# A change to a kernel

A Trainium2 kernel in raw Bass. Each change is traced through the code before it is run; then its result is given, and at the end why.

## The inputs

From the reference program:

~~~python
kernel_name = 'mk_metaformer_d1_conv_nhwc768_r4_41262d'
~~~

The reference program's inputs, by name, type and shape:

~~~text
x: float32 [4, 32, 32, 192]
L0_conv_Wq: float32 [192, 192]
L0_conv_bq: float32 [192]
L0_conv_Wk: float32 [192, 192]
L0_conv_bk: float32 [192]
L0_conv_Wv: float32 [192, 192]
L0_conv_bv: float32 [192]
L0_conv_Wp: float32 [192, 192]
L0_conv_bp: float32 [192]
L0_conv_rel_h: float32 [63, 16]
L0_conv_rel_w: float32 [63, 16]
L0_ffn_w1: float32 [768, 192]
L0_ffn_b1: float32 [768]
L0_ffn_alpha_w1: float32 [768]
L0_ffn_alpha_a1: float32 [192]
L0_ffn_w2: float32 [192, 768]
L0_ffn_b2: float32 [192]
L0_ffn_alpha_w2: float32 [192]
L0_ffn_alpha_a2: float32 [768]
~~~

## The kernel

This version passes the check below. Parts that the changes do not touch are left out, as marked.

~~~python
from contextlib import ExitStack
import concourse.bass as bass
from concourse import mybir
F32 = mybir.dt.float32
F16 = mybir.dt.float16
BF16 = mybir.dt.bfloat16
ALU = mybir.AluOpType
ACT = mybir.ActivationFunctionType
AX_X = mybir.AxisListType.X
P = 128
BATCH, GRID, C = 4, 32, 192
SEQ = GRID * GRID
TOKENS = BATCH * SEQ
NH = 12
HD = C // NH
QUAD = 4
# ... lines 17 to 21 left out
GROUP = 512
TILES = GROUP // P
GROUPS = TOKENS // GROUP
HID = 768
HT = HID // P
KT = SEQ // P
SLOT = 32
BLK = GRID // 2
MAGIC = 1.5 * 2.0 ** 23
QN, QP = -8.0, 7.0
def need(eng, sem, value):
    if not isinstance(value, int) or value > 0:
        eng.wait_ge(sem, value)
class Group:
    def __init__(self, it, s):
        self.it, self.s, self.n = it, s, it * 2 + s
        self.first = isinstance(it, int) and self.n == 0
        self.last = isinstance(it, int) and self.n == GROUPS - 1
    def after(self, k):
        return Group(self.it + (self.s + k) // 2, (self.s + k) % 2)
FIRST, LAST = Group(0, 0), Group(GROUPS // 2 - 1, 1)
def each_group(eng, emit):
    for s in range(2):
        emit(Group(0, s))
    with eng.Fori(1, GROUPS // 2 - 1) as it:
# ... lines 47 to 50 left out
class Phase:
# ... lines 52 to 60 left out
    def ps(self, name, shape, dt):
        return self.stack.enter_context(self.nc.psum_tensor(f"{self.name}_{name}", shape, dt))
# ... lines 63 to 76 left out
class Operands(Keep):
# ... lines 78 to 81 left out
    A_AT, B_AT, MAX_ROW = 4 * HD, 4 * HD + 2 * BLK, 4 * HD + 2 * BLK + 2 * (BLK - 1)
    N_LOADS = 4 + 4 + 1 + 2 * (4 + 5)
    assert MAX_ROW == P - 2
    def __init__(self, nc, stack, kept, qk_dram, v_dram, bias_dram):
        super().__init__(nc, stack, "op")
        self.qk_dram, self.v_dram, self.bias_dram = qk_dram, v_dram, bias_dram
        self.mix_q = [kept] + [self.sb(f"mix_q{i}", [P, self.VARIANTS, QUAD, SEQ], F16) for i in (1, 2)]
        self.mix_k = [self.sb(f"mix_k{i}", [P, QUAD, SEQ], F16) for i in range(3)]
        self.v_u = [self.sb(f"v_u{i}", [P, KT, QUAD, SLOT], F32) for i in range(3)]
        self.ident = self.sb("ident", [P, P], F32)
        self.sum_pick = self.sb("sum_pick", [P, QUAD], F32)
        self.consts, self.const_step, self.hot_out = self.sem("consts"), self.sem("const_step"), self.sem("hot_out")
        self.loaded = [self.sem(f"loaded{i}") for i in range(3)]
        early, late = (m[:, :, :, :].rearrange("p v j t -> p (v j t)") for m in self.mix_q[1:])
# ... lines 96 to 99 left out
        self.parts_area = late[:, 0:12 * GROUP]
        self.spare = late[:, 4 * tokens:].bitcast(F32)
        self.last_stored = self.sem("last_stored")
    def make_consts(self, pool, hot_a, hot_b, ones):
        consts, const_step, sum_pick = self.consts, self.const_step, self.sum_pick
        make_identity(pool, self.ident, const_step, consts)
        pool.memset(sum_pick[:, :], 0.0).then_inc(const_step, 1)
# ... lines 107 to 110 left out
        pool.affine_select(out=sum_pick[:, :], in_=sum_pick[:, :], compare_op=ALU.not_equal, fill=1.0, base=-HD,
# ... lines 112 to 115 left out
        for upper in (0, 2 * block):
            marks.append((hot_a, upper, block, cols))
            marks.append((hot_a, upper + block, block, rows))
            marks.append((hot_b, upper + block, block, cols))
        marks += [(hot_b, 2 * block, block, rows), (hot_b, 0, P, rows), (hot_b, P, P, rows)]
        for tile, at, n, pattern in marks:
            keys = tile[:, at:at + n].rearrange("p (r c) -> p r c", c=BLK)
# ... lines 123 to 125 left out
        for i in range(3):
            for part in range(2):
                for at, hot, n in ((self.A_AT + part * BLK, hot_a, BLK), (self.B_AT + part * (BLK - 1), hot_b, BLK - 1)):
                    pool.dma_start(self.mix_k[i][at:at + n, :, :], hot[0:n, :].unsqueeze(1).to_broadcast([n, QUAD, SEQ])).then_inc(self.hot_out, 16)
            pool.dma_start(self.mix_k[i][self.MAX_ROW:P, :, :], ones[:, :].unsqueeze(1).to_broadcast([2, QUAD, SEQ])).then_inc(self.hot_out, 16)
        pool.wait_ge(self.hot_out, 16 * 15)
        pool.nop().then_inc(consts, 1)
    def load_qkv(self, sp, image, i):
# ... lines 134 to 137 left out
        for r, part in enumerate((0, 0, 1, 1)):
            src = q_or_k(0, part).unsqueeze(1).to_broadcast([HD, self.VARIANTS, QUAD * SEQ])
            sp.dma_start(self.mix_q[i][r * HD:(r + 1) * HD, :, :, :].rearrange("p v j t -> p v (j t)"), src).then_inc(self.loaded[i], 16)
# ... lines 141 to 144 left out
    def load_bias(self, sp, u, i):
# ... lines 146 to 148 left out
        for part in range(2):
            for at, n, fill in ((self.A_AT + part * BLK, BLK, a_parts), (self.B_AT + part * (BLK - 1), BLK - 1, b_parts)):
                for variant, t, first in fill:
                    src = self.bias_dram[bass.ds(u, 1), part, t, first * QUAD:(first + n) * QUAD, :]
                    src = src.rearrange("u (r j) q -> (u r) (j q)", j=QUAD)
                    if fill is a_parts and variant == 3:
                        sp.dma_start(self.mix_q[i][at:at + n, 3:5, :, :].rearrange("p v j t -> p v (j t)"),
                                     src.unsqueeze(1).to_broadcast([n, 2, QUAD * SEQ])).then_inc(self.loaded[i], 16)
                        continue
                    sp.dma_start(self.mix_q[i][at:at + n, variant, :, :].rearrange("p j t -> p (j t)"), src).then_inc(self.loaded[i], 16)
class FfnInputs(Keep):
    N_PARAMS = 3 + NH
    def __init__(self, nc, stack, area, x, wp, bp, b1, b2, att_dram):
# ... lines 162 to 165 left out
        area, x_len, att_len = area[:, :, :, :].bitcast(F32).rearrange("p v j t -> p (v j t)"), TILES * C, NQUAD * GROUP
        self.x_in = [area[:, s * x_len:(s + 1) * x_len].rearrange("p (t c) -> p t c", c=C) for s in range(2)]
        self.att = [area[:, 2 * x_len + s * att_len:2 * x_len + (s + 1) * att_len].rearrange("p (g t) -> p g t", t=GROUP) for s in range(2)]
# ... lines 169 to 187 left out
class RelTables(Keep):
# ... lines 189 to 206 left out
    def make(self, dve):
        own, own2 = self.own, self.own2
        dve.wait_ge(self.mask_step, 2)
        dve.tensor_reduce(own[:, :], own2[:, :, :].rearrange("p a j -> p j a"), AX_X, ALU.add).then_inc(self.own_made, 1)
        dve.wait_ge(self.rel_in, 16 * 4)
        dve.wait_ge(self.own_made, 1)
        for t in range(2):
            for head in range(QUAD):
                dve.tensor_scalar(self.rel[t][:, :, head], self.rel_rows[t][:, :], own[:, head:head + 1], None, ALU.mult)
def phase_project(nc, x, wq, bq, wk, bk, wv, bv, tables, ops, qk_dram, v_dram):
    with Phase(nc, "pr") as ph:
        ident = ph.sb("ident", [P, P], F32)
# ... lines 219 to 227 left out
        x_t = [ph.sb(f"x_t{s}", [HALF, 2, GROUP], F32) for s in range(2)]
# ... lines 229 to 232 left out
        early = ops.mix_q[0][:, :, :, :].bitcast(F32).rearrange("p v j t -> p (v j t)")
        full = [early[:, s * 3 * GROUP:(s + 1) * 3 * GROUP].rearrange("p (c t) -> p c t", c=3) for s in range(2)]
        parts = [ops.parts_area[:, s * 6 * GROUP:(s + 1) * 6 * GROUP].rearrange("p (c h t) -> p c h t", c=3, h=2) for s in range(2)]
        v_st = [ph.sb(f"v_st{s}", [P, TILES, NH, SLOT], F32) for s in range(2)]
        t_ps = ph.ps("t_ps", [P, 2, GROUP], F32)
        qk_ps = [ph.ps(f"qk_ps{c}", [P, GROUP], F32) for c in range(3)]
        v_ps = ph.ps("v_ps", [P, TILES, 256], F32)
# ... lines 240 to 251 left out
        def _(sp):
# ... lines 253 to 258 left out
            for w, b, at in ((wq, bq, 0), (wk, bk, QC)):
                sp.dma_start(w_qk[:, :, 2, at:at + QC], w[:, P:C].rearrange("(h p) c -> p h c", h=2)).then_inc(weights_in, 16)
                sp.dma_start(b_qk[at:at + QC, 2:3], b[P:C].rearrange("(p o) -> p o", o=1)).then_inc(weights_in, 16)
# ... lines 262 to 266 left out
            def emit(g):
                if not (g.last or g.after(1).last):
                    sp.wait_ge(xn_done, g.n + 1)
                    load(g.after(2))
                image = g.it
                for c in range(3):
                    sp.wait_ge(hi_done, g.n * 3 + c + 1)
                    sp.wait_ge(lo_done, g.n * 3 + c + 1)
                    dst = qk_dram[bass.ds(image, 1), c, :, :, g.s * GROUP:(g.s + 1) * GROUP]
                    sp.dma_start(dst.rearrange("b h r t -> (b r) h t"), parts[g.s][:, c, :, :]).then_inc(stored[g.s], 16)
                    for half, quad in (((0, 0), (1, 1)), (), ((0, 2),))[c]:
                        for part in range(2):
                            sp.dma_start(ops.q_parts[quad][part * QC:(part + 1) * QC, bass.ds(image, 1), g.s * GROUP:(g.s + 1) * GROUP],
# ... lines 280 to 287 left out
        def _(pool):
            make_identity(pool, ident, zeroed, ident_made)
# ... lines 290 to 299 left out
            def emit(g):
                if not g.last:
                    inverse_std(g.after(1))
# ... lines 303 to 308 left out
        def _(dve):
            def normalise(g):
# ... lines 311 to 322 left out
                dve.tensor_tensor(r1, r0, r0, ALU.mult).then_inc(newton, 1)
                dve.wait_ge(newton, g.n * 3 + 1)
                dve.scalar_tensor_tensor(out=r2, in0=r1, scalar=-0.5, in1=var_eps[g.s][:, :], op0=ALU.mult, op1=ALU.mult).then_inc(newton, 1)
                dve.wait_ge(newton, g.n * 3 + 2)
                dve.scalar_tensor_tensor(out=r1, in0=r2, scalar=1.5, in1=r0, op0=ALU.add, op1=ALU.mult).then_inc(newton, 1)
                dve.wait_ge(newton, g.n * 3 + 3)
                need(dve, t_done, g.n - 1)
                for t in range(TILES):
                    last = dve.tensor_scalar(x_n[g.s][:, t, :], x_g[:, t, :], mv[:, t, 0:1], rs[:, 1, t:t + 1], ALU.subtract, ALU.mult)
# ... lines 332 to 341 left out
            def emit(g):
                if not g.last:
                    normalise(g.after(1))
                need(dve, lo_done, (g.n - 1) * 3)
                for c in range(3):
                    dve.wait_ge(qk_done, g.n * 3 + c + 1)
                    dve.tensor_scalar(full[g.s][:, c, :], qk_ps[c][:, :], b_qk[:, c:c + 1], s_qk[:, c:c + 1], ALU.add, ALU.mult).then_inc(f32_done, 1)
                dve.wait_ge(v_done, g.n + 1)
                need(dve, stored[g.s], g.it * (16 * per_group))
# ... lines 351 to 357 left out
        def _(act):
            def take_turned(g):
                act.wait_ge(t_done, g.n + 1)
                need(act, v_done, g.n - 1)
                act.activation(x_t[g.s][:, :, :], t_ps[0:HALF, :, :], ACT.Copy).then_inc(xt_ready, 1)
            take_turned(FIRST)
            def emit(g):
                need(act, stored[g.s], g.it * (16 * per_group))
                for c in range(3):
                    act.wait_ge(f32_done, g.n * 3 + c + 1)
                    act.activation(parts[g.s][:, c, 0, :], full[g.s][:, c, :], ACT.Copy).then_inc(hi_done, 1)
                    if c == 0 and not g.last:
                        take_turned(g.after(1))
            each_group(act, emit)
        @block.tensor
        def _(pe):
            def turn(g):
                pe.wait_ge(xn_done, g.n + 1)
                need(pe, xt_ready, g.n)
                for t in range(TILES):
                    for h in range(2):
                        last = pe.transpose(t_ps[0:HALF, h, t * P:(t + 1) * P], x_n[g.s][:, t, h * HALF:(h + 1) * HALF], ident[:, :])
# ... lines 380 to 383 left out
            def emit(g):
                pe.wait_ge(xt_ready, g.n + 1)
                for c in range(3):
                    need(pe, f32_done, (g.n - 1) * 3 + c + 1)
# ... lines 388 to 390 left out
                if not g.last:
                    turn(g.after(1))
                need(pe, v_out, g.n)
# ... lines 394 to 398 left out
def phase_rel_bias(nc, tables, bias_dram, ops, prepare):
    PER = 8
    RING = 3
    TURN_AFTER = 4
    with Phase(nc, "rb") as ph:
# ... lines 404 to 409 left out
        b_ps = [ph.ps(f"b_ps{i}", [P, PER, BATCH, GRID], F32) for i in range(RING)]
# ... lines 411 to 422 left out
        def _(pool):
            for c in range(2 * chunks):
                need(pool, tab_lo, c - 1)
# ... lines 426 to 434 left out
        @block.sync
        def _(sp):
            prep.load(sp)
            for i, (quad, t) in enumerate(work):
                sp.wait_ge(hi_done, (i + 1) * chunks)
                sp.wait_ge(lo_done, (i + 1) * chunks)
                for part in range(2):
                    dst = bias_dram.rearrange("(b g) h t r q -> g h t r b q", g=NQUAD)[quad, part, t]
                    sp.dma_start(dst, stage[i % 2][:, part, :, :]).then_inc(stored[i % 2], 16)
                if i == 3:
                    ops.load_qkv(sp, 0, 0)
                    sp.wait_ge(stored[1], 64)
                    sp.wait_ge(stored[0], 64)
                    ops.load_bias(sp, 0, 0)
            sp.wait_ge(stored[0], 32 * NQUAD)
        @block.tensor
        def _(pe):
            for i, (quad, t) in enumerate(work):
                q = q_parts[quad][:, :, :].rearrange("p b (R C r c) -> p b R C r c", R=2, C=2, r=BLK)
                for ch in range(chunks):
                    k = i * chunks + ch
                    if i < 2:
                        pe.wait_ge(tab_lo, k + 1)
                    need(pe, lo_done, k - RING + 1)
                    for j in range(PER):
                        at = ch * PER + j
                        rhs = q[:, :, at // BLK, :, at % BLK, :] if t == 0 else q[:, :, :, at // BLK, :, at % BLK]
                        for part in range(2):
                            last = pe.matmul(b_ps[k % RING][:, j, :, :], tab[t][:, part, GRID - 1 - at, :], rhs, start=(part == 0), stop=(part == 1))
                    last.then_inc(mm_done, 1)
                if i == TURN_AFTER:
                    prep.turn(pe, 0)
            prep.turn(pe, 1)
        def spots(i, t, ch):
            half, first = divmod(ch * PER, BLK)
            for other in range(2):
                places = []
                for part in range(2):
                    st = stage[i % 2][:, part, :, :].rearrange("p b (R C r c) -> p b R C r c", R=2, C=2, r=BLK)
                    if t == 0:
                        places.append(st[:, :, half, other, first:first + PER, :].rearrange("p b r c -> p r b c"))
                    else:
                        places.append(st[:, :, other, half, :, first:first + PER].rearrange("p b r c -> p c b r"))
                yield b_ps[(i * chunks + ch) % RING][:, :, :, other * BLK:(other + 1) * BLK], places[0], places[1]
        @block.scalar
        def _(act):
            for i, (quad, t) in enumerate(work):
                if i < 2:
                    for c in range(i * chunks, (i + 1) * chunks):
                        act.wait_ge(diff_done, c + 1)
                        act.activation(table_part(c, 0), diff[c % 2][:, :, :, :].rearrange("p a r h -> p a (r h)"), ACT.Copy).then_inc(tab_hi, 1)
                need(act, stored[i % 2], 32 * (i // 2))
                for ch in range(chunks):
                    k = i * chunks + ch
                    act.wait_ge(mm_done, k + 1)
                    for value, hi, lo in spots(i, t, ch):
                        last = act.activation(hi, value, ACT.Copy)
                    last.then_inc(hi_done, 1)
        @block.vector
        def _(dve):
            for i, (quad, t) in enumerate(work):
                if i < 2:
                    for c in range(i * chunks, (i + 1) * chunks):
                        dve.wait_ge(tab_hi, c + 1)
                        dve.tensor_tensor(table_part(c, 1), diff[c % 2][:, :, :, :].rearrange("p a r h -> p a (r h)"), table_part(c, 0),
                                          ALU.subtract).then_inc(tab_lo, 1)
                for ch in range(chunks):
                    k = i * chunks + ch
                    dve.wait_ge(hi_done, k + 1)
                    for value, hi, lo in spots(i, t, ch):
                        last = dve.tensor_tensor(lo, value, hi, ALU.subtract)
                    last.then_inc(lo_done, 1)
                if i == 0:
                    prep.scales(dve)
                if i == TURN_AFTER:
                    prep.finish(dve, 0)
            prep.finish(dve, 1)
def phase_attention(nc, ops, ffn_in, out_dram):
    STEPS = 2 * KT
    LAG = 2
# ... lines 515 to 520 stand in the diff
        consts, loaded, N_LOADS = ops.consts, ops.loaded, ops.N_LOADS
        probs = [ph.sb(f"probs{i}", [P, QUAD, GROUP], F32) for i in range(PRING)]
        piece_max = ph.sb("piece_max", [P, PIECES], F32)
        row_max = ph.sb("row_max", [P, QUAD * KT], F32)
        neg_max = ph.sb("neg_max", [QUAD * KT, 2, P], F16)
        o_sb = [ph.sb(f"o_sb{i}", [P, GROUP], F32) for i in range(2)]
        inv = ph.sb("inv", [P, TILES * QUAD], F32)
# ... lines 528 to 536 stand in the diff
        piece_done, reduced = ph.sem("piece_done"), ph.sem("reduced")
        max_done, max_turned, neg_hi, neg_done = (ph.sem(n) for n in ("max_done", "max_turned", "neg_hi", "neg_done"))
        o_out, sums_done, inv_done, wide_done, spread_done, norm_done = (
            ph.sem(n) for n in ("o_out", "sums_done", "inv_done", "wide_done", "spread_done", "norm_done"))
        o_stored = [ph.sem(f"o_stored{i}") for i in range(2)]
        block = ph.block()
        class Unit:
            def __init__(self, u, image, static):
                self.u, self.image, self.buf = u, image, static % 3
                self.quad = static % NQUAD
                self.turn = image
                self.first, self.last = isinstance(u, int) and u == 0, isinstance(u, int) and u == UNITS - 1
            def after(self, k):
                static = self.buf + k
                return Unit(self.u + k, self.image + static // 3, static)
        def each_unit(eng, emit):
            emit(Unit(0, 0, 0))
            with eng.Fori(0, 3) as r:
                for k in range(1, 4):
                    emit(Unit(r * 3 + k, r + k // 3, k))
            for u in (UNITS - 2, UNITS - 1):
# ... lines 558 to 569 stand in the diff
        @block.sync
        def _(sp):
            def load(unit):
                ops.load_qkv(sp, unit.image, unit.buf)
                ops.load_bias(sp, unit.u, unit.buf)
            def load_max(unit):
                sp.wait_ge(neg_done, unit.u + 1)
                mix = mix_q[unit.buf]
                for part in range(2):
                    sp.dma_start(mix[MAX_ROW + part:MAX_ROW + part + 1, 0, :, :].rearrange("o j (t p) -> o (j t) p", p=P),
                                 neg_max[:, part, :]).then_inc(max_loaded[unit.buf], 16)
                sp.wait_ge(max_loaded[unit.buf], (unit.turn + 1) * 32)
                sp.dma_start(mix[MAX_ROW:P, 1:ops.VARIANTS, :, :].rearrange("h v j t -> h v (j t)"),
                             mix[MAX_ROW:P, 0:1, :, :].rearrange("h v j t -> h v (j t)").to_broadcast([2, ops.VARIANTS - 1, QUAD * SEQ])
                             ).then_inc(max_spread[unit.buf], 16)
            def store(unit, half):
                sp.wait_ge(norm_done, unit.u * 2 + half + 1)
                dst = out_dram[bass.ds(unit.image * 2 + half, 1), :, unit.quad, :].rearrange("n p t -> (n p) t")
                sp.dma_start(dst, o_n[half][:, :]).then_inc(o_stored[half], 16)
            ops.load_qkv(sp, 0, 1)
            sp.wait_ge(ops.last_stored, 32 * NQUAD)
            ops.load_bias(sp, 1, 1)
            ffn_in.load_wp(sp)
            load_max(Unit(0, 0, 0))
            def emit(unit):
                if not (isinstance(unit.u, int) and unit.u + 2 >= UNITS):
                    need(sp, pv_done, unit.u * STEPS)
                    load(unit.after(2))
                if not unit.first:
                    store(unit.after(-1), 1)
                store(unit, 0)
                if not unit.last:
                    load_max(unit.after(1))
            each_unit(sp, emit)
            sp.wait_ge(o_stored[0], 16 * UNITS)
            sp.wait_ge(o_stored[1], 16 * (UNITS - 1))
            ffn_in.load_biases(sp)
            ffn_in.load(sp, FIRST)
            ffn_in.load(sp, FIRST.after(1))
            store(Unit(UNITS - 1, BATCH - 1, UNITS - 1), 1)
            for half in range(2):
                sp.wait_ge(o_stored[half], 16 * UNITS)
        @block.tensor
# ... lines 613 to 628 stand in the diff
                step = unit.u * STEPS + n
                if j % 2 == 0:
                    need(pe, exp_done, step * 2 + pair - 1)
                keys, queries = slice(kt * P, (kt + 1) * P), slice(half * GROUP, (half + 1) * GROUP)
                last = pe.matmul(s_ps[pair][:, j % 2, :], mix_k[unit.buf][:, j, keys], mix_q[unit.buf][:, ops.VARIANT_OF[kt], j, queries],
                                 start=True, stop=True)
                if j % 2 == 1:
                    last.then_inc(scores_done, 1)
            def weigh(unit, n):
                half, at = divmod(n, KT)
                kt = TILE_ORDER[at]
                step = unit.u * STEPS + n
                pe.wait_ge(exp_done, step * 2 + 2)
                if at == 0:
                    need(pe, o_out, unit.u * 2 + half)
                for j in range(QUAD):
                    last = pe.matmul(o_ps[j * SLOT:(j + 1) * SLOT, :], v_u[unit.buf][:, kt, j, :], probs[n % PRING][:, j, :],
                                     start=(at == 0), stop=(at == KT - 1), tile_position=(0, j * SLOT))
                last.then_inc(pv_done, 1)
# ... lines 648 to 662 stand in the diff
            first = Unit(0, 0, 0)
            pe.wait_ge(loaded[0], 16 * N_LOADS)
            for i in range(PIECES):
                piece(first, i)
            turn(first)
            def emit(unit):
                nxt = unit.after(1)
                pe.wait_ge(max_loaded[unit.buf], (unit.turn + 1) * 32)
                if not unit.last:
                    pe.wait_ge(loaded[nxt.buf], (nxt.turn + 1) * (16 * N_LOADS))
                for n in range(STEPS):
                    if n == 2:
# ... lines 675 to 688 stand in the diff
                            sums(owner, half)
                        if owner and n == SPREAD_AT[1 - half]:
                            spread(owner, half)
                    if n == TURN_AT and not unit.last:
                        turn(nxt)
            each_unit(pe, emit)
            last = Unit(UNITS - 1, BATCH - 1, UNITS - 1)
            for n in range(STEPS - LAG, STEPS):
                weigh(last, n)
            sums(last, 1)
            spread(last, 1)
        @block.scalar
        def _(act):
            def exps(unit, n):
                step = unit.u * STEPS + n
                need(act, pv_done, step - PRING + 1)
                for pair in range(2):
                    act.wait_ge(scores_done, step * 2 + pair + 1)
                    act.activation(probs[n % PRING][:, 2 * pair:2 * pair + 2, :], s_ps[pair][:, :, :], ACT.Exp).then_inc(exp_done, 1)
            def take_out(unit, half):
                act.wait_ge(pv_done, unit.u * STEPS + (half + 1) * KT)
                need(act, norm_done, unit.u * 2 + half - 1)
                act.activation(o_sb[half][:, :], o_ps[:, :], ACT.Copy).then_inc(o_out, 1)
            def emit(unit):
                for n in range(STEPS):
                    exps(unit, n)
                    if n == O_AT[0] and not unit.first:
                        take_out(unit.after(-1), 1)
                    if n == O_AT[1]:
                        take_out(unit, 0)
            each_unit(act, emit)
            take_out(Unit(UNITS - 1, BATCH - 1, UNITS - 1), 1)
        @block.vector
# ... lines 722 to 728 stand in the diff
                halves = piece_max[:, :].rearrange("p (r k) -> p r k", k=2)
                dve.tensor_tensor(row_max[:, :], halves[:, :, 0], halves[:, :, 1], ALU.max).then_inc(max_done, 1)
            def negate(unit):
                dve.wait_ge(max_turned, unit.u + 1)
# ... lines 733 to 753 stand in the diff
            join_max(first)
            negate(first)
            def emit(unit):
                nxt = unit.after(1)
                for n in range(STEPS):
                    if not unit.last:
                        for i in pieces(n):
                            reduce_piece(nxt, i)
                        if n == MAX_AT:
                            join_max(nxt)
                    for half, owner in ((1, None if unit.first else unit.after(-1)), (0, unit)):
                        if owner and n == SUMS_AT[1 - half]:
                            invert(owner, half)
                        if owner and n == SPREAD_AT[1 - half]:
                            normalise(owner, half)
                    if n == TURN_AT and not unit.last:
                        negate(nxt)
            each_unit(dve, emit)
            last = Unit(UNITS - 1, BATCH - 1, UNITS - 1)
            invert(last, 1)
            normalise(last, 1)
class Weights:
    def __init__(self, stack, nc, w1, aw1, aa1, w2, aw2, aw2_cols, aa2):
        def sb(name, shape, dt):
            return stack.enter_context(nc.sbuf_tensor(f"wt_{name}", shape, dt))
        self.dram = (w1, aw1, aa1, w2, aw2, aw2_cols, aa2)
        self.w1_t = sb("w1_t", [HALF, 2, HID], BF16)
        self.w2_t = sb("w2_t", [P, HT, C], BF16)
        self.s1 = sb("s1", [P, HT], F32)
        self.s2_row = sb("s2_row", [P, C], F32)
        self.step = sb("step", [P, 6], F32)
        self.bound = sb("bound", [P, 4], F32)
        self.inv_a1, self.inv_a2 = self.step[:, 4:5], self.step[:, 5:6]
    def __call__(self, ph, ops):
        self.aw1_sb, self.inv_w1 = ph.sb("aw1_sb", [P, HT], F32), ph.sb("inv_w1", [P, HT], F32)
        self.aw2_sb, self.inv_w2 = ph.sb("aw2_sb", [HALF, 2], F32), ph.sb("inv_w2", [HALF, 2], F32)
        self.aa1_row, self.aa2_row = ops.spare[:, 2 * HID:2 * HID + C], ph.sb("aa2_row", [P, HID], F32)
        self.w1_f, self.w2_f = ph.sb("w1_f", [P, HT, C], F32), ops.spare[0:HALF, 0:2 * HID].rearrange("p (h c) -> p h c", h=2)
        wide1, wide2 = (v[:, :, :, :].bitcast(BF16).rearrange("p k h e -> p (k h e)") for v in ops.v_u[1:])
        self.w1_q = wide1[:, 0:HT * C].rearrange("p (t c) -> p t c", c=C)
        self.w2_q = wide2[0:HALF, 0:2 * HID].rearrange("p (h c) -> p h c", h=2)
        self.ident = ph.sb("ident", [P, P], BF16)
        self.w_ps = ph.ps("w_ps", [P, 2, 2 * GROUP], BF16)
        self.zeroed, self.ident_made, self.params_in, self.chained, self.turned, self.copied = (
            ph.sem(n) for n in ("zeroed", "ident_made", "params_in", "chained", "turned", "copied"))
        self.scaled, self.stepped, self.quantised = ph.sem("scaled"), ph.sem("stepped"), ph.sem("quantised")
        self.links = 0
        return self
    def pool(self, pool):
        make_identity(pool, self.ident, self.zeroed, self.ident_made)
    def load(self, sp):
        w1, aw1, aa1, w2, aw2, aw2_cols, aa2 = self.dram
        for dst, src in ((self.w1_f[:, :, :], w1.rearrange("(t p) c -> p t c", p=P)), (self.w2_f[:, :, :], w2.rearrange("(h p) c -> p h c", h=2)),
                         (self.aw1_sb[:, :], aw1), (self.aw2_sb[:, :], aw2_cols), (self.s2_row[:, :], aw2.partition_broadcast(P)),
                         (self.aa1_row[:, :], aa1.partition_broadcast(P)), (self.aa2_row[:, :], aa2.partition_broadcast(P))):
            sp.dma_start(dst, src).then_inc(self.params_in, 16)
    def chain(self, dve, ins):
        ins.then_inc(self.chained, 1)
        self.links += 1
        dve.wait_ge(self.chained, self.links)
    def scales(self, dve):
        step, link = self.step, lambda ins: self.chain(dve, ins)
        dve.wait_ge(self.params_in, 16 * 7)
        dve.reciprocal(self.inv_w1[:, :], self.aw1_sb[:, :]).then_inc(self.scaled, 1)
        dve.reciprocal(self.inv_w2[:, :], self.aw2_sb[:, :]).then_inc(self.scaled, 1)
        link(dve.tensor_reduce(step[:, 0:1], self.aa1_row[:, :], AX_X, ALU.add))
        link(dve.tensor_reduce(step[:, 1:2], self.aa2_row[:, :], AX_X, ALU.add))
        link(dve.tensor_scalar(step[:, 2:3], step[:, 0:1], 1.0 / C, None, ALU.mult))
        link(dve.tensor_scalar(step[:, 3:4], step[:, 1:2], 1.0 / HID, None, ALU.mult))
        link(dve.reciprocal(step[:, 4:6], step[:, 2:4]))
        link(dve.tensor_scalar(self.s1[:, :], self.aw1_sb[:, :], step[:, 2:3], None, ALU.mult))
        link(dve.tensor_scalar(self.s2_row[:, :], self.s2_row[:, :], step[:, 3:4], None, ALU.mult))
        for at, edge, limit, op in ((0, 10.0, QP, ALU.min), (1, -10.0, QN, ALU.max)):
            link(dve.tensor_scalar(self.bound[:, at:at + 1], self.inv_a2, edge, MAGIC, ALU.mult, ALU.add))
            link(dve.tensor_scalar(self.bound[:, 2 + at:3 + at], self.bound[:, at:at + 1], MAGIC + limit, None, op))
    def quantise(self, pool):
        pool.wait_ge(self.scaled, 2)
        w1 = [(self.w1_f[:, i, :], self.w1_q[:, i, :], self.inv_w1[:, i:i + 1]) for i in range(HT)]
        w2 = [(self.w2_f[:, i, :], self.w2_q[:, i, :], self.inv_w2[:, i:i + 1]) for i in range(2)]
        steps = 0
        for work in (w1, w2):
            for src, dst, inv in work:
                pool.tensor_scalar(src, src, inv, MAGIC, ALU.mult, ALU.add).then_inc(self.stepped, 1)
            steps += len(work)
            pool.wait_ge(self.stepped, steps)
            for src, dst, inv in work:
# ... lines 840 to 842 left out
            for src, dst, inv in work:
                last = pool.tensor_scalar(dst, src, -MAGIC, None, ALU.add)
            last.then_inc(self.quantised, 1)
    def turn(self, pe, which):
        pe.wait_ge(self.quantised, which + 1)
        if which == 0:
            pe.wait_ge(self.ident_made, 1)
            for h in range(2):
                for t in range(HT):
                    last = pe.transpose(self.w_ps[0:HALF, h, t * P:(t + 1) * P], self.w1_q[:, t, h * HALF:(h + 1) * HALF], self.ident[:, :])
        else:
            pe.wait_ge(self.copied, 1)
            for t in range(HT):
                for h in range(2):
                    last = pe.transpose(self.w_ps[:, t // 3, t % 3 * 256 + h * HALF:t % 3 * 256 + (h + 1) * HALF],
                                        self.w2_q[:, h, t * P:(t + 1) * P], self.ident[0:HALF, 0:HALF])
        last.then_inc(self.turned, 1)
    def finish(self, dve, which):
        dve.wait_ge(self.turned, which + 1)
# ... lines 862 to 867 left out
def phase_ffn(nc, ffn_in, wt, out):
    with Phase(nc, "ff") as ph:
        wp_sb, bp_row, b2_row, b1_sb, x_in, att = ffn_in.wp_sb, ffn_in.bp_row, ffn_in.b2_row, ffn_in.b1_sb, ffn_in.x_in, ffn_in.att
        params_in, x_loaded, att_loaded, N_PARAMS = ffn_in.params_in, ffn_in.x_loaded, ffn_in.att_loaded, ffn_in.N_PARAMS
        ident = ph.sb("ident", [P, P], BF16)
# ... lines 873 to 884 left out
        y_t = [ph.sb(f"y_t{s}", [HALF, 2, GROUP], BF16) for s in range(2)]
        hid = ph.sb("hid", [P, HT, GROUP], F32)
        hid_r = ph.sb("hid_r", [P, HT, GROUP], F32)
        hid_q = [ph.sb(f"hid_q{s}", [P, HT, GROUP], BF16) for s in range(2)]
        ffn = [ph.sb(f"ffn{s}", [P, TILES, C], F32) for s in range(2)]
        res = [ph.sb(f"res{s}", [P, TILES, C], F32) for s in range(2)]
        p_ps = ph.ps("p_ps", [P, TILES, 256], F32)
        t_ps = ph.ps("t_ps", [P, 2, GROUP], BF16)
        h_ps = [ph.ps(f"h_ps{i}", [P, GROUP], F32) for i in range(3)]
        f_ps = ph.ps("f_ps", [P, TILES, 256], F32)
# ... lines 895 to 907 left out
        def _(sp):
# ... lines 909 to 911 left out
            def emit(g):
                if not (g.last or g.after(1).last):
                    sp.wait_ge(y_done, g.n + 1)
                    ffn_in.load(sp, g.after(2))
                if not (g.first or g.after(-1).first):
                    store(g.after(-2))
            each_group(sp, emit)
            store(LAST.after(-1))
# ... lines 920 to 923 left out
        def _(pool):
            make_identity(pool, ident, zeroed, ident_made)
# ... lines 926 to 939 left out
            def add_b2(g):
                pool.wait_ge(y_done, g.n + 1)
                need(pool, res_done, g.n - 1)
# ... lines 943 to 945 left out
            def stage_c(g):
                pool.wait_ge(scaled, g.n + 1)
                pool.wait_ge(yb_done, g.n + 1)
                need(pool, stored[g.s], g.it * 16)
# ... lines 950 to 952 left out
            add_bias(FIRST.after(1))
            inverse_std(FIRST.after(1))
            add_b2(FIRST)
            def emit(g):
                if not (g.last or g.after(1).last):
                    add_bias(g.after(2))
                    inverse_std(g.after(2))
                if not g.first:
                    stage_c(g.after(-1))
                if not g.last:
                    add_b2(g.after(1))
# ... lines 964 to 966 left out
        def _(dve):
            def residual(g):
# ... lines 969 to 971 left out
                need(dve, yb_done, g.n - 1)
# ... lines 973 to 982 left out
            def normalise(g):
# ... lines 984 to 986 left out
                dve.tensor_tensor(r1, r0, r0, ALU.mult).then_inc(newton, 1)
                dve.wait_ge(newton, g.n * 3 + 1)
                dve.scalar_tensor_tensor(out=r2, in0=r1, scalar=-0.5, in1=var_eps[g.s][:, :], op0=ALU.mult, op1=ALU.mult).then_inc(newton, 1)
                dve.wait_ge(newton, g.n * 3 + 2)
                dve.scalar_tensor_tensor(out=r1, in0=r2, scalar=1.5, in1=r0, op0=ALU.add, op1=ALU.mult).then_inc(newton, 1)
                dve.wait_ge(newton, g.n * 3 + 3)
                for t in range(TILES):
                    last = dve.tensor_scalar(y_n[:, t, :], y[g.s][:, t, :], mv[:, t, 0:1], rs[:, 1, t:t + 1], ALU.subtract, ALU.mult)
                last.then_inc(yn_done, 1)
                dve.wait_ge(yn_done, g.n + 1)
                dve.tensor_scalar(y_r[:, :, :], y_n[:, :, :], wt.inv_a1, MAGIC, ALU.mult, ALU.add).then_inc(yr_done, 1)
# ... lines 998 to 1000 left out
                need(dve, t_done, g.n - 1)
                dve.tensor_scalar(y_q[g.s][:, :, :], y_n[:, :, :], -MAGIC, None, ALU.add).then_inc(yq_done, 1)
            def stage_b(g, hf):
                part = slice(hf * half_h, (hf + 1) * half_h)
                if hf == 0:
                    need(dve, f_done, g.n - 1)
# ... lines 1007 to 1010 left out
            def stage_c(g):
                dve.wait_ge(f_done, g.n + 1)
                need(dve, res_done, g.n - 1)
                for t in range(TILES):
                    last = dve.tensor_tensor(ffn[g.s][:, t, :], f_ps[:, t, 0:C], wt.s2_row[:, :], ALU.mult)
# ... lines 1016 to 1019 left out
            residual(FIRST.after(1))
            def emit(g):
                if not g.last:
                    normalise(g.after(1))
                stage_b(g, 0)
                if not (g.last or g.after(1).last):
                    residual(g.after(2))
                stage_b(g, 1)
                if not g.first:
                    stage_c(g.after(-1))
# ... lines 1030 to 1032 left out
        def _(act):
            act.wait_ge(magic_made, 1)
            act.wait_ge(params_in, 16 * N_PARAMS)
            def emit(g):
                act.wait_ge(t_done, g.n + 1)
                need(act, h_done, (g.n - 1) * HT)
                act.activation(y_t[g.s][:, :, :], t_ps[0:HALF, :, :], ACT.Copy).then_inc(yt_ready, 1)
                need(act, round_done, g.n * 2)
# ... lines 1041 to 1043 left out
                need(act, hq_done, g.n * 2)
# ... lines 1045 to 1050 left out
        def _(pe):
            def project(g):
                pe.wait_ge(att_loaded[g.s], (g.it + 1) * 16)
                need(pe, y_done, g.n)
# ... lines 1055 to 1059 left out
            def hidden(g):
                pe.wait_ge(yq_done, g.n + 1)
                need(pe, yt_ready, g.n)
                for t in range(TILES):
                    for h in range(2):
                        last = pe.transpose(t_ps[0:HALF, h, t * P:(t + 1) * P], y_q[g.s][:, t, h * HALF:(h + 1) * HALF], ident[:, :])
                last.then_inc(t_done, 1)
                pe.wait_ge(yt_ready, g.n + 1)
                for t in range(HT):
                    need(pe, gelu_done, g.n * HT + t - 2)
# ... lines 1070 to 1072 left out
            def second(g):
                need(pe, scaled, g.n)
# ... lines 1075 to 1082 left out
            project(FIRST.after(1))
            def emit(g):
                hidden(g)
                if not (g.last or g.after(1).last):
                    project(g.after(2))
                if not g.first:
                    second(g.after(-1))
            each_group(pe, emit)
            second(LAST)
def build(nc, a, out):
    qk_dram = nc.dram_tensor("qk_parts", (BATCH, 3, 2, P, SEQ), F16).ap()
    v_dram = nc.dram_tensor("v_rows", (BATCH, P, KT, NH * SLOT), F32).ap()
    bias_dram = nc.dram_tensor("bias_parts", (UNITS, 2, 2, P, SEQ), F16).ap()
    att_dram = nc.dram_tensor("att", (GROUPS, P, NQUAD, GROUP), F32).ap()
# ... lines 1097 to 1108 left out
def kernel(**inputs):
# ... lines 1110 to 1115 left out
    for name, value in inputs.items():
# ... lines 1117 to 1129 left out
        for key, array in laid.items():
            array = _np.ascontiguousarray(array)
            arrays[f"in_{key}"] = array
            args[key] = nc.dram_tensor(f"in_{key}", array.shape, _mybir.dt.from_np(array.dtype), kind="ExternalInput").ap()
    out = nc.dram_tensor("out_0", (TOKENS, C), _mybir.dt.float32, kind="ExternalOutput").ap()
# ... lines 1135 to 1137 left out
~~~

## The check

Each version is built for the chip and then run in the instruction-level simulator with its race detector on. The run must end, and the outputs must be finite and agree with the reference within bounds. A version can fail by a data race, a semaphore race, a deadlock, NaN or inf, wrong values, a read of memory that it has not written, or a refusal by the build. The simulator fills memory that was never written with NaN and refuses most reads of bytes that still belong to an earlier tile.

## Change 1, to the kernel above

~~~diff
--- before.py
+++ after.py
@@ -515,6 +515,7 @@
     PRING = 4
     PIECES = QUAD * KT * 2
     PER_STEP = 5
+    RING = 3
     with Phase(nc, "at") as ph:
         mix_q, mix_k, v_u, ident, sum_pick = ops.mix_q, ops.mix_k, ops.v_u, ops.ident, ops.sum_pick
         MAX_ROW, TILE_ORDER = ops.MAX_ROW, ops.TILE_ORDER
@@ -528,9 +529,8 @@
         inv_wide = ph.sb("inv_wide", [P, TILES * QUAD, SLOT], F32)
         o_n = [ph.sb(f"o_n{i}", [P, GROUP], F32) for i in range(2)]
         s_ps = [ph.ps(f"s_ps{i}", [P, 2, GROUP], F32) for i in range(2)]
-        m_ps = [ph.ps(f"m_ps{i}", [P, GROUP], F32) for i in range(2)]
+        r_ps = [ph.ps(f"r_ps{i}", [P, GROUP], F32) for i in range(RING)]
         o_ps = ph.ps("o_ps", [P, GROUP], F32)
-        x_ps = ph.ps("x_ps", [P, GROUP], F32)
         max_loaded = [ph.sem(f"max_loaded{i}") for i in range(3)]
         max_spread = [ph.sem(f"max_spread{i}") for i in range(3)]
         scores_done, exp_done, pv_done = (ph.sem(n) for n in ("scores_done", "exp_done", "pv_done"))
@@ -558,12 +558,26 @@
                 emit(Unit(u, u // 3, u))
         def pieces(n):
             return range(min(n * PER_STEP, PIECES), min((n + 1) * PER_STEP, PIECES))
+        BEFORE, AFTER = (0, 1, 1, 2, 2), 4
         MAX_AT = -(-PIECES // PER_STEP)
         TURN_AT = MAX_AT + 1
         O_AT = (LAG - 1, KT + LAG - 1)
         SUMS_AT = (O_AT[0] + 1, O_AT[1] + 1)
         SPREAD_AT = (SUMS_AT[0] + 1, SUMS_AT[1] + 1)
         assert SPREAD_AT[0] < SUMS_AT[1] and SPREAD_AT[1] < TURN_AT < STEPS
+        USES = []
+        for n in range(STEPS):
+            USES += [("piece", i) for i in pieces(n)] + [("half", 1 - k) for k in range(2) if n == SUMS_AT[k]]
+        assert len(USES) % RING == 0
+        USES.append(("maxima", 0))
+        def r_bank(kind, i):
+            return r_ps[USES.index((kind, i)) % RING]
+        def wait_bank(eng, kind, i, nxt):
+            at = USES.index((kind, i)) - RING
+            if at >= 0 and USES[at][0] == "piece":
+                need(eng, reduced, nxt.u * PIECES + USES[at][1] + 1)
+            if at >= 0 and USES[at][0] == "half":
+                need(eng, norm_done, nxt.u * 2 - 1 - USES[at][1])
         @block.gpsimd
         def _(pool):
             ffn_in.clear(pool)
@@ -613,16 +627,15 @@
         def _(pe):
             def piece(unit, i):
                 j, qt, kh = i // (2 * KT), i // 2 % KT, i % 2
-                need(pe, reduced, unit.u * PIECES + i - 1)
+                wait_bank(pe, "piece", i, unit)
                 for variant, first, n in ops.SEGMENTS:
                     if first // GROUP == kh:
-                        last = pe.matmul(m_ps[i % 2][:, first % GROUP:first % GROUP + n], mix_q[unit.buf][0:MAX_ROW, variant, j, qt * P:(qt + 1) * P],
+                        last = pe.matmul(r_bank("piece", i)[:, first % GROUP:first % GROUP + n], mix_q[unit.buf][0:MAX_ROW, variant, j, qt * P:(qt + 1) * P],
                                          mix_k[unit.buf][0:MAX_ROW, j, first:first + n], start=True, stop=True)
                 last.then_inc(piece_done, 1)
             def turn(unit):
                 pe.wait_ge(max_done, unit.u + 1)
-                need(pe, norm_done, unit.u * 2 - 1)
-                pe.transpose(x_ps[0:QUAD * KT, 0:P], row_max[:, :], ident[:, :]).then_inc(max_turned, 1)
+                pe.transpose(r_bank("maxima", 0)[0:QUAD * KT, 0:P], row_max[:, :], ident[:, :]).then_inc(max_turned, 1)
             def scores(unit, n, j):
                 half, kt = n // KT, TILE_ORDER[n % KT]
                 pair = j // 2
@@ -648,15 +661,15 @@
             def sums(unit, half):
                 pe.wait_ge(o_out, unit.u * 2 + half + 1)
                 need(pe, norm_done, unit.u * 2 + half)
-                if half == 1 and not unit.last:
-                    pe.wait_ge(neg_done, unit.u + 2)
-                for t in range(TILES):
-                    last = pe.matmul(x_ps[:, t * QUAD:(t + 1) * QUAD], o_sb[half][:, t * P:(t + 1) * P], sum_pick[:, :], start=True, stop=True)
+                if not (unit.last or half == 1 and unit.after(1).last):
+                    wait_bank(pe, "half", half, unit.after(1 + half))
+                for t in range(TILES):
+                    last = pe.matmul(r_bank("half", half)[:, t * QUAD:(t + 1) * QUAD], o_sb[half][:, t * P:(t + 1) * P], sum_pick[:, :], start=True, stop=True)
                 last.then_inc(sums_done, 1)
             def spread(unit, half):
                 pe.wait_ge(wide_done, unit.u * 2 + half + 1)
                 for t in range(TILES):
-                    last = pe.transpose(x_ps[:, t * P:(t + 1) * P],
+                    last = pe.transpose(r_bank("half", half)[:, t * P:(t + 1) * P],
                                         inv_wide[:, t * QUAD:(t + 1) * QUAD, :].rearrange("p h r -> p (h r)"), ident[:, :])
                 last.then_inc(spread_done, 1)
             pe.wait_ge(consts, 3)
@@ -675,14 +688,16 @@
                         pe.wait_ge(max_spread[unit.buf], (unit.turn + 1) * 16)
                     todo = [] if unit.last else list(pieces(n))
                     for j in range(QUAD):
+                        for i in todo[BEFORE[j]:BEFORE[j + 1]]:
+                            piece(nxt, i)
                         scores(unit, n, j)
-                        for i in todo[j:j + 1]:
-                            piece(nxt, i)
+                    for i in todo[BEFORE[QUAD]:AFTER]:
+                        piece(nxt, i)
                     if n >= LAG:
                         weigh(unit, n - LAG)
                     elif not unit.first:
                         weigh(unit.after(-1), STEPS + n - LAG)
-                    for i in todo[QUAD:]:
+                    for i in todo[AFTER:]:
                         piece(nxt, i)
                     for half, owner in ((1, None if unit.first else unit.after(-1)), (0, unit)):
                         if owner and n == SUMS_AT[1 - half]:
@@ -722,7 +737,7 @@
         def _(dve):
             def reduce_piece(unit, i):
                 dve.wait_ge(piece_done, unit.u * PIECES + i + 1)
-                dve.tensor_reduce(piece_max[:, i:i + 1], m_ps[i % 2][:, :], AX_X, ALU.max).then_inc(reduced, 1)
+                dve.tensor_reduce(piece_max[:, i:i + 1], r_bank("piece", i)[:, :], AX_X, ALU.max).then_inc(reduced, 1)
             def join_max(unit):
                 dve.wait_ge(reduced, (unit.u + 1) * PIECES)
                 need(dve, max_turned, unit.u)
@@ -733,21 +748,21 @@
                 if not unit.first:
                     prev = unit.after(-1)
                     dve.wait_ge(max_loaded[prev.buf], (prev.turn + 1) * 32)
-                turned = x_ps[0:QUAD * KT, 0:P]
+                turned = r_bank("maxima", 0)[0:QUAD * KT, 0:P]
                 dve.tensor_scalar(neg_max[:, 0, :], turned, -1.0, None, ALU.mult).then_inc(neg_hi, 1)
                 dve.wait_ge(neg_hi, unit.u + 1)
                 dve.scalar_tensor_tensor(out=neg_max[:, 1, :], in0=turned, scalar=-1.0, in1=neg_max[:, 0, :],
                                          op0=ALU.mult, op1=ALU.subtract).then_inc(neg_done, 1)
             def invert(unit, half):
                 dve.wait_ge(sums_done, unit.u * 2 + half + 1)
-                dve.reciprocal(inv[:, :], x_ps[:, 0:TILES * QUAD]).then_inc(inv_done, 1)
+                dve.reciprocal(inv[:, :], r_bank("half", half)[:, 0:TILES * QUAD]).then_inc(inv_done, 1)
                 dve.wait_ge(inv_done, unit.u * 2 + half + 1)
                 need(dve, spread_done, unit.u * 2 + half)
                 dve.tensor_copy(inv_wide[:, :, :], inv[:, :].unsqueeze(2).to_broadcast([P, TILES * QUAD, SLOT])).then_inc(wide_done, 1)
             def normalise(unit, half):
                 dve.wait_ge(spread_done, unit.u * 2 + half + 1)
                 need(dve, o_stored[half], unit.u * 16)
-                dve.tensor_tensor(o_n[half][:, :], o_sb[half][:, :], x_ps[:, :], ALU.mult).then_inc(norm_done, 1)
+                dve.tensor_tensor(o_n[half][:, :], o_sb[half][:, :], r_bank("half", half)[:, :], ALU.mult).then_inc(norm_done, 1)
             first = Unit(0, 0, 0)
             for i in range(PIECES):
                 reduce_piece(first, i)
~~~

### Trace

1. Hunks in order.
   - Constants: `RING = 3`.
   - PSUM: `m_ps` (2 tensors) and `x_ps` give way to `r_ps`, 3 tensors of [P, 512] F32.
   - Schedule: `BEFORE`, `AFTER`, the list `USES`, and the helpers `r_bank` and `wait_bank`; `wait_bank` waits on `reduced` or `norm_done`.
   - PE `piece`: its wait becomes `wait_bank`, and its output becomes a ring bank.
   - PE `turn`: the `norm_done` wait goes, and the output is `r_bank("maxima", 0)`.
   - PE `sums` and `spread`: the `neg_done` wait goes, `wait_bank` comes in, and both write the bank of `("half", half)`.
   - PE step loop: pieces are placed differently around `scores` and `weigh`.
   - DVE: `reduce_piece`, `negate`, `invert` and `normalise` read the ring banks.

2. PSUM space. One [P, 2, 512] F32 tensor is 4096 bytes per partition, so `s_ps` takes 2 x 2 = 4 banks. `r_ps` takes 3 and `o_ps` takes 1. The sum is 8, and the Trainium skill's PSUM page gives 8 banks of 2 KiB. It fits exactly. Every ring access is a PE write or a DVE read with one PSUM input, which are legal: `normalise` pairs SBUF `o_sb` with PSUM, and `invert` reads one tensor.

3. Constants. KT = 1024 / 128 = 8, STEPS = 16, LAG = 2, PIECES = 4 * 8 * 2 = 64. MAX_AT = 13 and TURN_AT = 14. O_AT = (1, 9), SUMS_AT = (2, 10), SPREAD_AT = (3, 11). The printed assert holds: 3 < 10 and 11 < 14 < 16.

4. `USES` by hand. Steps 0 and 1 give pieces 0-9 at indices 0-9. Step 2 gives pieces 10-14 at 10-14, then `("half", 1)` at 15 (bank 0). Step 3 gives pieces 15-19 at 16-20. By the end of step 10, 55 pieces and one half occupy 0-55, so `("half", 0)` sits at 56 (bank 2). Step 11 gives pieces 55-59 at 57-61. Step 12 gives pieces 60-63 at 62-65. Length 66 is divisible by 3, so the second assert holds; maxima is at 66, bank 0.

5. Prologue: does `piece(first, i)` hang or overrun a bank? For u = 0, `need(eng, reduced, USES[at][1] + 1)` asks for the piece three uses back. Where the earlier use is a half, the value is 0 - 1 - half, which is negative, so there is no wait. Piece 57 (index 59) skips its wait, and the real previous user of bank 2 is piece 52 at index 53. Piece 56 (index 58) has already waited for piece 54's reduction, `reduced >= 55`, and DVE reduces in order, so piece 52 has been read. Piece 17 (index 18) is covered likewise by piece 16's wait on piece 14. No overrun there.

6. Do the pieces in a step still all get emitted once? With todo of 5: `todo[0:1]` before j = 0, `todo[1:2]` before j = 2, `todo[2:4]` after the scores, `todo[4:]` after `weigh`. Each appears once and in order.

7. `sums(unit 0, half 0)` at step 10: index 56 minus 3 is 53, piece 52, so it waits for `reduced >= 64 + 53`. DVE reduces pieces 50-54 of unit 1 in its step 10 before `invert`, and PE issued them earlier in that step. This wait can be met.

8. How long is the half's bank held? `sums` writes it at step 10, DVE `invert` reads it, `spread` writes it at step 11, and `normalise` reads it and raises `norm_done`. The next user of bank 2 is index 59, which is piece 57, in step 11. Is that piece before or after `spread` on the PE queue?

9. In PE's `emit`, the step body places every piece first, ending with `for i in todo[AFTER:]:`, and only afterwards runs `for half, owner in (...)` with `sums` and `spread`. So in step 11 of unit 0 the PE order is: piece 55, scores j = 0 and 1, piece 56, scores j = 2 and 3, piece 57, piece 58, `weigh`, piece 59, then `spread(unit 0, 0)`.

10. Values for unit 0, nxt.u = 1. Piece 55 (index 57) waits on index 54, piece 53; piece 56 (index 58) waits on index 55, piece 54. Both can be met, since those reductions belong to DVE step 10. Piece 57 (index 59) finds `USES[56] = ("half", 0)` and executes `need(eng, norm_done, nxt.u * 2 - 1 - 0)`, which is `norm_done >= 1`.

11. Who raises `norm_done` to 1? Only `normalise(unit 0, 0)`, which begins with `dve.wait_ge(spread_done, 1)`. The first `spread_done` increment is on the last transpose of `spread(unit 0, 0)`, which stands after piece 57 on the same PE instruction stream. A wait on that stream keeps `spread` from being issued, and the pull-ahead that the Trainium skill grants TensorE covers only weight loads; its matmuls stay in program order. The cycle is closed: piece 57 waits for normalise, normalise for spread, spread is behind piece 57.

12. Could an earlier increment satisfy it? Unit 0 has no half-1 owner (`None if unit.first`), so no `normalise` runs before step 11 and `norm_done` is 0. DVE is stuck too: its step 11 runs `reduce_piece(nxt, 57)` before `normalise`, and that needs `piece_done >= 64 + 58`. A second cycle stands independently.

13. The same pattern for half 1: index 15 is followed by piece 17 at index 18, emitted in step 3, while `spread(owner, 1)` comes at the end of step 3. For unit 0 the value is 1 * 2 - 2 = 0, so no wait is made; unit 1 would need 2 and block the same way. Unit 0's step 11 is met first.

14. Remaining places. `turn` writes bank 0 at index 66; its `max_done` wait covers all reductions of that unit, and unit 0's half 1 is absent, so nothing there strikes earlier. The dropped `neg_done` wait concerns `sums` of half 1, which is not reached.

15. Forecast: the stall is certain on every schedule, in unit 0 at step 11, because the ring reuses the half's bank after only two further pieces while `spread` sits after five. No race, NaN or build limit comes ahead of it in the printed lines. The expected result is a deadlock.

Verdict before the run: it deadlocks (chance of passing: 3 in 100).

### Result

The version deadlocked.

~~~text
DeadlockException: Deadlock detected!
simulate(): machine quiescent with 50 timeline(s) still parked — deadlock:
  core 0 I-2030: parked on SemWait { wait: SyncWait { sync_type: semaphore, id: 175, ant_name: Some("at_norm_done"), wait_mode: sem_ge_imm, wait_value: Some(1), wait_reg: None }, receive_overhead_ns: 0 }
  core 0 I-2985: parked on SemWait { wait: SyncWait { sync_type: semaphore, id: 175, ant_name: Some("at_norm_done"), wait_mode: sem_ge_imm, wait_value: Some(1), wait_reg: None }, receive_overhead_ns: 29 }
  core 0 I-5898: parked on SemWait { wait: SyncWait { sync_type: semaphore, id: 161, ant_name: Some("at_scores_done"), wait_mode: sem_ge_
~~~

## Trying a fix

Steps 10 and 11 found it. I-2030 and I-2985 both await `at_norm_done` at 1: piece 57 and `store(unit 0, 0)` each ask that. I-5898 awaits `at_scores_done`; the rest is cut. `sums` and `spread` need separate ring uses; half 1, step 13, likewise.

~~~diff
--- before.py
+++ after.py
@@ -568,7 +568,9 @@
         USES = []
         for n in range(STEPS):
-            USES += [("piece", i) for i in pieces(n)] + [("half", 1 - k) for k in range(2) if n == SUMS_AT[k]]
+            USES += [("piece", i) for i in pieces(n)]
+            USES += [("sums", 1 - k) for k in range(2) if n == SUMS_AT[k]]
+            USES += [("spread", 1 - k) for k in range(2) if n == SPREAD_AT[k]]
+        USES.append(("maxima", 0))
         assert len(USES) % RING == 0
-        USES.append(("maxima", 0))
         def r_bank(kind, i):
             return r_ps[USES.index((kind, i)) % RING]
@@ -577,5 +579,7 @@
             if at >= 0 and USES[at][0] == "piece":
                 need(eng, reduced, nxt.u * PIECES + USES[at][1] + 1)
-            if at >= 0 and USES[at][0] == "half":
+            if at >= 0 and USES[at][0] == "sums":
+                need(eng, inv_done, nxt.u * 2 - 1 - USES[at][1])
+            if at >= 0 and USES[at][0] == "spread":
                 need(eng, norm_done, nxt.u * 2 - 1 - USES[at][1])
         @block.gpsimd
@@ -663,12 +667,14 @@
                 need(pe, norm_done, unit.u * 2 + half)
                 if not (unit.last or half == 1 and unit.after(1).last):
-                    wait_bank(pe, "half", half, unit.after(1 + half))
-                for t in range(TILES):
-                    last = pe.matmul(r_bank("half", half)[:, t * QUAD:(t + 1) * QUAD], o_sb[half][:, t * P:(t + 1) * P], sum_pick[:, :], start=True, stop=True)
+                    wait_bank(pe, "sums", half, unit.after(1 + half))
+                for t in range(TILES):
+                    last = pe.matmul(r_bank("sums", half)[:, t * QUAD:(t + 1) * QUAD], o_sb[half][:, t * P:(t + 1) * P], sum_pick[:, :], start=True, stop=True)
                 last.then_inc(sums_done, 1)
             def spread(unit, half):
                 pe.wait_ge(wide_done, unit.u * 2 + half + 1)
-                for t in range(TILES):
-                    last = pe.transpose(r_bank("half", half)[:, t * P:(t + 1) * P],
+                if not (unit.last or half == 1 and unit.after(1).last):
+                    wait_bank(pe, "spread", half, unit.after(1 + half))
+                for t in range(TILES):
+                    last = pe.transpose(r_bank("spread", half)[:, t * P:(t + 1) * P],
                                         inv_wide[:, t * QUAD:(t + 1) * QUAD, :].rearrange("p h r -> p (h r)"), ident[:, :])
                 last.then_inc(spread_done, 1)
@@ -756,5 +762,5 @@
             def invert(unit, half):
                 dve.wait_ge(sums_done, unit.u * 2 + half + 1)
-                dve.reciprocal(inv[:, :], r_bank("half", half)[:, 0:TILES * QUAD]).then_inc(inv_done, 1)
+                dve.reciprocal(inv[:, :], r_bank("sums", half)[:, 0:TILES * QUAD]).then_inc(inv_done, 1)
                 dve.wait_ge(inv_done, unit.u * 2 + half + 1)
                 need(dve, spread_done, unit.u * 2 + half)
@@ -763,5 +769,5 @@
                 dve.wait_ge(spread_done, unit.u * 2 + half + 1)
                 need(dve, o_stored[half], unit.u * 16)
-                dve.tensor_tensor(o_n[half][:, :], o_sb[half][:, :], r_bank("half", half)[:, :], ALU.mult).then_inc(norm_done, 1)
+                dve.tensor_tensor(o_n[half][:, :], o_sb[half][:, :], r_bank("spread", half)[:, :], ALU.mult).then_inc(norm_done, 1)
             first = Unit(0, 0, 0)
             for i in range(PIECES):
~~~

Piece 57 now waits for `inv_done`, raised from the earlier `sums`. Piece 62 waits for `norm_done` after `spread` has been issued. The list has 68 uses plus maxima, 69 in all, so the assert now covers the whole cycle. Maxima moves to bank 2; `max_done` covers piece 61 there, and `max_loaded` covers the next reuse. PSUM stays at eight banks. The remaining risk is a skipped wait in unit 0 or an unseen later hazard. Chance of passing: 88 in 100.

The patched version passed the check.

The pass confirms that separate slots let all units finish, with no hazard reported on the simulated schedules. It does not test the moved assert or the new `spread` wait alone, and the patched version was not run on a chip. The patch cures the fault and keeps the three-bank ring. It adds an order: `spread` of half 0 now waits for piece 57's reduction, and `spread` of half 1 for piece 17's, except where no next unit's pieces are issued. Half 1 is mended by the same lines, and no other printed place needs it.

## Why change 1 failed

A wait cannot precede, on the same queue, work that it depends on. The rule comes from the code: PE issues its pieces ahead of `spread`, so a piece may not wait for what `spread` releases later in the same step. Before the change, pieces used `m_ps` and waited only on `reduced`, while sums and spread shared `x_ps`. A chip would hang too (not run); the Trainium skill's page on hangs lists unsatisfiable semaphore waits as a cause.

The trace in hindsight. The forecast was right, and steps 8 to 11 decided it. Step 12's DVE cycle also holds: the reduction of piece 57 needs `piece_done` at 64 + 58 = 122 and precedes `normalise`. Step 13's half 1 pattern recounts to 0 in unit 0 and 2 in unit 1; the failing run stopped before that later block. The patched version lacks it, since piece 17 there waits on `inv_done`, raised by step 2's `invert`. The failing run confirms the deadlock; its message does not settle step 5's check for overruns in the prologue.

To carry over. When separate PSUM buffers are merged into a ring, list each engine's emission order and check that a bank's next user comes after the last instruction of the previous holder on every queue involved. A use that spans two schedule steps, like sums then spread, must hold its slot for both or take a separate slot, with its own release, for each.
